# A change to a kernel

A Trainium2 kernel in Tile for eight cores. Each change is traced through the code before it is run; then its result is given, and at the end why.

## The inputs

From the reference program:

~~~python
kernel_name = 'mk_seq_preln_d2_jaxref_r8_dfd815'
~~~

The reference program's inputs, by name, type and shape, before any split over the cores:

~~~text
L0_attn_x: bfloat16 [1, 2048, 128]
L0_attn_Wq: bfloat16 [16, 128]
L0_attn_bq: bfloat16 [16]
L0_attn_Wk: bfloat16 [16, 128]
L0_attn_bk: bfloat16 [16]
L0_attn_Wv: bfloat16 [128, 128]
L0_attn_bv: bfloat16 [128]
L0_attn_gamma: bfloat16 [1]
L0_ffn_gate_w: bfloat16 [128, 64]
L0_ffn_gate_bias: bfloat16 [64]
L0_ffn_all_gate_proj: bfloat16 [64, 128, 96]
L0_ffn_all_up_proj: bfloat16 [64, 128, 96]
L0_ffn_all_down_proj: bfloat16 [64, 96, 128]
L0_ffn_sh_gate: bfloat16 [128, 192]
L0_ffn_sh_up: bfloat16 [128, 192]
L0_ffn_sh_down: bfloat16 [192, 128]
L1_attn_W_off: bfloat16 [128, 64]
L1_attn_b_off: bfloat16 [64]
L1_attn_W_attn: bfloat16 [128, 32]
L1_attn_b_attn: bfloat16 [32]
L1_attn_W_out: bfloat16 [128, 128]
L1_attn_b_out: bfloat16 [128]
L1_ffn_gate_w: bfloat16 [8, 128]
L1_ffn_gate_up_proj: bfloat16 [8, 1024, 128]
L1_ffn_down_proj: bfloat16 [8, 128, 512]
~~~

## The kernel

This version passes the check below. Parts that the changes do not touch are left out, as marked.

~~~python
import concourse.bass as bass
from concourse import mybir
F32 = mybir.dt.float32
F32R = mybir.dt.float32r
BF16 = mybir.dt.bfloat16
FP16 = mybir.dt.float16
I32 = mybir.dt.int32
AF = mybir.ActivationFunctionType
ALU = mybir.AluOpType
AX = mybir.AxisListType
ET = mybir.EngineType
EPS = 1e-5
def input_shard_spec():
    return {}
def kernel(tc, ins, outs):
    nc = tc.nc
    out = outs[0]
    V, S, T, G = nc.vector, nc.scalar, nc.tensor, nc.gpsimd
    x = ins["L0_attn_x"]
    with (
        tc.sbuf_pool(name="const", bufs=1) as cp,
        tc.sbuf_pool(name="work", bufs=2) as wp,
# ... lines 23 to 25 left out
    ):
        def big(shape=None):
            return pp.tile(shape or [128, 2, 512], F32, tag="big", bufs=3, name="big")
        def sm(shape, dt=F32):
            return pp.tile(shape, dt, tag="sm", bufs=2, name="sm")
        S.preload_act_table_set("natural_log_exp_and_others")
        pid = S.partition_id()
        xT = cp.tile([128, 1, 2048], BF16, name="xT")
        nc.sync.dma_start_transpose(xT[:], x[0, :, :])
        xo = cp.tile([128, 2, 128], BF16, name="xo")
        S.dma_start(out=xo[:], in_=x[0, bass.ds(pid * 256, 256), :].rearrange("(a p) d -> p a d", p=128))
        wqk = cp.tile([16, 2, 128], BF16, name="wqk")
        nc.sync.dma_start(out=wqk[:, 1, :], in_=ins["L0_attn_Wk"][:, :])
        nc.sync.dma_start(out=wqk[:, 0, :], in_=ins["L0_attn_Wq"][:, :])
        bqk = cp.tile([16, 2], BF16, name="bqk")
        nc.sync.dma_start(out=bqk[:, 1:2], in_=ins["L0_attn_bk"][:].unsqueeze(1))
        nc.sync.dma_start(out=bqk[:, 0:1], in_=ins["L0_attn_bq"][:].unsqueeze(1))
        wv = cp.tile([128, 128], BF16, name="wv")
        S.dma_start(out=wv[:], in_=ins["L0_attn_Wv"][:, :])
        oneb = cp.tile([128, 128], BF16, name="oneb")
        V.memset(oneb[:], 1.0)
        def warm(n):
            pw = sm([128, 128])
            for _ in range(n):
                T.matmul(pw[:], oneb[:], oneb[:], start=True, stop=True)
        warm(33)
        ones32 = cp.tile([128, 128], F32, name="ones32")
        G.memset(ones32[:], 1.0)
        id32 = cp.tile([128, 128], F32, name="id32")
        G.affine_select(id32[:], ones32[:], [[-1, 128]], ALU.is_equal, 0.0, base=0, channel_multiplier=1)
        wT = cp.tile([128, 2, 4, 32], BF16, name="wT")
        G.memset(wT[:], 0.0)
        rep = cp.tile([16, 4, 32], BF16, name="rep")
        G.memset(rep[:], 0.0)
        neg4 = cp.tile([128, 128], BF16, name="neg4")
        G.memset(neg4[:], 0.0)
        kz = cp.tile([128, 4, 512], BF16, name="kz")
        G.memset(kz[:], 0.0)
        Va = cp.tile([128, 16, 8, 17], BF16, name="Va")
        G.memset(Va[:, :, :, 16:17], 1.0)
        bvb = cp.tile([128, 128], BF16, name="bvb")
        G.dma_start(out=bvb[:], in_=ins["L0_attn_bv"][:].partition_broadcast(128))
        gam = cp.tile([128, 1], BF16, name="gam")
        G.dma_start(out=gam[:], in_=ins["L0_attn_gamma"][:].partition_broadcast(128))
        gwb = cp.tile([128, 64], BF16, name="gwb")
        G.dma_start(out=gwb[:], in_=ins["L0_ffn_gate_w"][:, :])
        gbb = cp.tile([128, 64], BF16, name="gbb")
        G.dma_start(out=gbb[:], in_=ins["L0_ffn_gate_bias"][:].partition_broadcast(128))
        gam32 = cp.tile([128, 1], F32, name="gam32")
        gw32 = cp.tile([128, 64], F32, name="gw32")
        gbb2 = cp.tile([128, 64], F32, name="gbb2")
        onec = cp.tile([128, 128], BF16, name="onec")
        V.memset(onec[:], 1.0 / 128)
        epst = cp.tile([128, 1], F32, name="epst")
        V.memset(epst[:], EPS)
        cmat = cp.tile([128, 128], BF16, name="cmat")
        V.tensor_scalar(cmat[:], id32[:], -1.0 / 128, None, ALU.add)
        idb = cp.tile([128, 128], BF16, name="idb")
        V.tensor_copy(idb[:], id32[:])
        V.tensor_copy(rep[:, :, 0:16], id32[0:16, 0:16].unsqueeze(1).broadcast_to([16, 4, 16]))
        idh = cp.tile([128, 128], FP16, name="idh")
        V.tensor_scalar(idh[:], id32[:], 4.0, None, ALU.mult)
        hmask = cp.tile([128, 8], F32, name="hmask")
        V.tensor_reduce(hmask[:], id32[:].rearrange("p (c a b) -> p a c b", c=4, b=2)[:, 0:8], AX.XY, ALU.add)
        hmB = cp.tile([128, 8, 128], BF16, name="hmB")
# ... lines 91 to 93 left out
        wqkc = cp.tile([16, 2, 128], BF16, name="wqkc")
        ws = sp.tile([16, 2], F32, name="ws")
# ... lines 96 to 99 left out
        wvc = cp.tile([128, 128], BF16, name="wvc")
        wvT = cp.tile([128, 128], BF16, name="wvT")
        wvs = sp.tile([128, 1], F32, name="wvs")
        sq = wp.tile([128, 2048], BF16, name="sq", tag="A", bufs=1)
        sqo = cp.tile([128, 256], BF16, name="sqo")
        xoT = cp.tile([128, 256], BF16, name="xoT")
# ... lines 106 to 110 left out
        pt = pp.tile([128, 256], BF16, tag="sm", bufs=2, name="pto")
        for hf in range(2):
# ... lines 113 to 124 left out
        lnk = wp.tile([128, 512], F32, name="lnk", tag="hid", bufs=4)
# ... lines 126 to 128 left out
        T.transpose(pt[:, 0, :], wqkc[:, 0, :], idb[0:16, 0:16])
        T.transpose(pt[:, 1, :], wqkc[:, 1, :], idb[0:16, 0:16])
        V.tensor_copy(wT[:, :, :, 0:16], pt[:].unsqueeze(2).broadcast_to([128, 2, 4, 16]))
        bqk32 = cp.tile([128, 2], F32, name="bqk32")
        V.tensor_scalar(bqk32[:, 0:1], kvv[:, 1, 0:1], sc, None, ALU.mult)
        V.tensor_copy(bqk32[:, 1:2], kvv[:, 1, 1:2])
        ptv = pp.tile([128, 128], BF16, tag="sm", bufs=2, name="ptv")
        T.transpose(ptv[:], wvc[:], idb[:])
        V.tensor_copy(wvT[:], ptv[:])
        kv = sm([128, 512])
# ... lines 139 to 143 left out
        lno = wp.tile([128, 256], F32, name="lno", tag="hid", bufs=4)
        S.activation(lno[:], bo2[:, 0, 0:256], AF.Ln, bias=epst[:])
        S.activation(lno[:], lno[:], AF.Exp, scale=-0.5)
        pv = sm([128, 16])
        for j in range(16):
            T.matmul(pv[:, j:j + 1], sq[:, j * 128:(j + 1) * 128], onec[:, 0:1], start=(j == 0), stop=(j == 15), skip_group_check=True)
        rc = cp.tile([128, 16], F32, name="rc")
        S.activation(rc[:], pv[:, 0:16], AF.Ln, bias=epst[:])
        S.activation(rc[:], rc[:], AF.Exp, scale=-0.5)
        kf = wp.tile([128, 512], F32, name="kf", tag="hid", bufs=4)
        V.tensor_tensor(kf[:], kv[:], lnk[:], ALU.mult)
        def kzw(c, act):
            rs = slice(32 * c, 32 * c + 16)
            if act:
                S.activation(kz[rs, c, :], kf[rs, :], AF.Identity, bias=bqk32[rs, 1:2])
            else:
                V.tensor_scalar(kz[rs, c, :], kf[rs, :], bqk32[rs, 1:2], None, ALU.add)
        kab = sp.tile([128, 1], F32, name="kab")
        V.tensor_reduce(kab[:], kf[:], AX.X, ALU.max, apply_absolute_value=True)
        bka = sp.tile([16, 1], F32, name="bka")
        V.scalar_tensor_tensor(bka[:], bqk32[0:16, 1:2], -1.0, bqk32[0:16, 1:2], ALU.mult, ALU.max)
        kzw(0, False)
        kzw(1, True)
        for c in (2, 3):
            G.tensor_scalar(kz[32 * c:32 * c + 16, c, :], kf[32 * c:32 * c + 16, :], bqk32[32 * c:32 * c + 16, 1:2], None, ALU.add)
        pk = sm([1, 128])
        T.transpose(pk[:], kab[:], id32[:])
        qf = wp.tile([128, 256], F32, name="qf", tag="hid", bufs=4)
        V.tensor_tensor(qf[:], bo2[:, 0, 256:512], lno[:], ALU.mult)
        qT = cp.tile([128, 256], BF16, name="qT")
        V.tensor_scalar(qT[:], qf[:], bqk32[:, 0:1], None, ALU.add)
        qz = cp.tile([128, 8, 256], BF16, name="qz")
        def q_blocks(hf):
            ms = slice(hf * 128, (hf + 1) * 128)
            V.tensor_tensor(qz[:, :, ms], hmB[:], qT[:, ms].unsqueeze(1).broadcast_to([128, 8, 128]), ALU.mult)
        kr = sp.tile([1, 32], F32, name="kr")
        V.tensor_reduce(kr[:], pk[:].rearrange("p (c r) -> p r c", c=4), AX.X, ALU.max)
        q_blocks(0)
        pk2 = sm([16, 1])
        T.matmul(pk2[:], kr[:, 0:16], ones32[0:1, 0:1], start=True, stop=True)
        warm(10)
        Cq = cp.tile([128, 8, 256], BF16, name="Cq")
        PATH_A = {0, 1}
        tiles = [(hf, nt) for hf in range(2) for nt in range(16)]
        st_ = {}
        def score(i):
            hf, nt = tiles[i]
            s = big()
            st_[i] = [s, None, None]
            c, j = divmod(nt, 4)
            for b in range(2):
                T.matmul(s[:, b, :], kz[:, c, j * 128:(j + 1) * 128], qz[:, 4 * b:4 * b + 4, hf * 128:(hf + 1) * 128], start=True, stop=True)
        def relu(i):
            hf, nt = tiles[i]
            s = st_[i][0]
            r = wp.tile([128, 2, 512], FP16, name="relu", tag="t2k", bufs=3)
            st_[i][1] = r
            if i in PATH_A:
                S.activation(r[:], s[:], AF.Relu)
            else:
                V.scalar_tensor_tensor(r[:].rearrange("p a (h m) -> p (a h) m", m=128), s[:].rearrange("p a (h m) -> p (a h) m", m=128), 0.0, Cq[:, :, hf * 128:(hf + 1) * 128], ALU.max, ALU.subtract)
        for i in range(3):
            score(i)
        relu(0)
        relu(1)
        kmx = sp.tile([16, 1], F32, name="kmx")
        V.tensor_scalar(kmx[:], pk2[:], bka[:], 1.25 * 1.02, ALU.add, ALU.mult)
        hk = cp.tile([16, 8, 128], BF16, name="hk")
        V.tensor_scalar(hk[:], hmB[0:16], kmx[:], None, ALU.mult)
        qa = cp.tile([16, 256], BF16, name="qa")
        V.scalar_tensor_tensor(qa[:], qT[0:16], -1.0, qT[0:16], ALU.mult, ALU.max)
        def shift(hf):
            ms = slice(hf * 128, (hf + 1) * 128)
            for k in range(2):
# ... lines 218 to 221 left out
                if hf == 0:
                    yield "V"
                    V.tensor_scalar(Cq[:, 4 * k:4 * k + 4, ms], b[:], -18.75, 13.0, ALU.add, ALU.max)
                else:
                    yield "A"
                    S.activation(Cq[:, 4 * k:4 * k + 4, ms], b[:], AF.Copy)
                    G.tensor_scalar(Cq[:, 4 * k:4 * k + 4, ms], Cq[:, 4 * k:4 * k + 4, ms], -18.75, 13.0, ALU.add, ALU.max)
        def q_second():
            yield "V"
            G.tensor_tensor(qz[:, :, 128:256], hmB[:], qT[:, 128:256].unsqueeze(1).broadcast_to([128, 8, 128]), ALU.mult)
        for _ in shift(0):
            pass
        warm(14)
        relu(2)
        def values(c):
            vr = sm([128, 4, 8, 16])
            for j in range(4):
                n = c * 4 + j
                T.matmul(vr[:, j].rearrange("p a b -> p (a b)"), xT[:, 0, n * 128:(n + 1) * 128], wvT[:], start=(j == 0), stop=(j == 3), skip_group_check=True)
            for j in range(4):
                n = c * 4 + j
                S.activation(Va[:, n, :, 0:16], vr[:, j], AF.Copy, scale=rc[:, n:n + 1])
        Wg = cp.tile([128, 6144], BF16, name="Wg")
        Wu = cp.tile([128, 6144], BF16, name="Wu")
        Wd = cp.tile([128, 48, 128], BF16, name="Wd")
        shg = cp.tile([128, 192], BF16, name="shg")
        shu = cp.tile([128, 192], BF16, name="shu")
        shd = cp.tile([96, 2, 128], BF16, name="shd")
        def weight_loads():
            q = nc.sync
            q.dma_start(out=shg[:], in_=ins["L0_ffn_sh_gate"][:, :])
            q.dma_start(out=shu[:], in_=ins["L0_ffn_sh_up"][:, :])
            q.dma_start(out=shd[:], in_=ins["L0_ffn_sh_down"][:, :].rearrange("(a p) d -> p a d", a=2))
            q.dma_start(out=Wg[:].rearrange("p (e h) -> p e h", h=96), in_=ins["L0_ffn_all_gate_proj"][:, :, :].rearrange("e d h -> d e h"))
            q.dma_start(out=Wu[:].rearrange("p (e h) -> p e h", h=96), in_=ins["L0_ffn_all_up_proj"][:, :, :].rearrange("e d h -> d e h"))
            q.dma_start(out=Wd[:], in_=ins["L0_ffn_all_down_proj"][:, :, :].rearrange("e h d -> (e h) d").rearrange("(p c) d -> p c d", c=48))
        gup = cp.tile([128, 1, 8192], BF16, name="gup")
        dnT = cp.tile([128, 4, 1024], BF16, name="dnT")
        woff = cp.tile([128, 64], BF16, name="woff")
        wat = cp.tile([128, 32], BF16, name="wat")
        boff = cp.tile([128, 96], BF16, name="boff")
        wout = cp.tile([128, 128], BF16, name="wout")
        boutb = cp.tile([128, 128], BF16, name="boutb")
        gw1 = cp.tile([8, 128], BF16, name="gw1")
        wcat = cp.tile([128, 64], BF16, name="wcat")
        wcc = cp.tile([128, 64], F32, name="wcc")
        bcat = cp.tile([128, 64], F32, name="bcat")
        g1T = cp.tile([128, 8], F32, name="g1T")
        wsum = cp.tile([128, 128], F32, name="wsum")
        iota16 = cp.tile([128, 32, 16], BF16, name="iota16")
        iota8 = cp.tile([128, 32, 8], BF16, name="iota8")
        m8c = cp.tile([128, 8], F32, name="m8c")
        blk = cp.tile([128, 8], F32, name="blk")
        sel = cp.tile([128, 8, 16], F32, name="sel")
        XB = cp.tile([128, 8, 8], F32, name="XB")
        def late_loads():
            q = nc.sync
            q.dma_start(out=woff[:], in_=ins["L1_attn_W_off"][:, :])
            q.dma_start(out=wat[:], in_=ins["L1_attn_W_attn"][:, :])
# ... lines 281 to 291 left out
            G.iota(iota16[:], [[0, 32], [1, 16]], base=0, channel_multiplier=0, allow_small_or_imprecise_dtypes=True)
            G.iota(iota8[:], [[0, 32], [1, 8]], base=0, channel_multiplier=0, allow_small_or_imprecise_dtypes=True)
        def late_consts():
            yield "P"
            p = sm([128, 192])
            T.matmul(p[:, 0:128], oneb[:], wout[:], start=True, stop=False, skip_group_check=True)
            T.matmul(p[:, 128:192], cmat[:], wcat[:], start=False, stop=True, skip_group_check=True)
            yield "V"
# ... lines 300 to 302 left out
            p2 = sm([128, 8], BF16)
            T.transpose(p2[:], gw1[:], idb[0:8, 0:8])
            yield "V"
            V.tensor_copy(g1T[:], p2[:])
            yield "V"
            V.tensor_reduce(m8c[:], id32[:].rearrange("p (q b) -> p b q", b=8), AX.X, ALU.add)
            yield "V"
            V.tensor_reduce(blk[:], id32[:].rearrange("p (j a) -> p j a", a=16), AX.X, ALU.add)
            yield "V"
            V.tensor_reduce(sel[:, 0, :], id32[:].rearrange("p (a b) -> p a b", b=8), AX.X, ALU.add)
            G.tensor_copy(sel[:, 1:8, :], sel[:, 0:1, :].broadcast_to([128, 7, 16]))
        base = cp.tile([128, 2, 128], F32, name="base")
        mhalf = cp.tile([128, 1], F32, name="mhalf")
        G.memset(mhalf[:], -0.5)
        def residual():
# ... lines 318 to 321 left out
            for hf in range(2):
                t = sp.tile([128, 128], F32, name="xnr")
# ... lines 324 to 329 left out
        def stats(src):
            st = sp.tile([128, 6], F32, name="bst")
            V.bn_stats(st[:], src)
            mv = sp.tile([128, 2], F32, name="mv")
            V.bn_aggr(mv[:], st[:])
            rs = sp.tile([128, 1], F32, name="rs")
            G.tensor_scalar(rs[:], mv[:, 1:2], EPS, None, ALU.add)
            G.tensor_tensor(rs[:], rs[:], mhalf[:], ALU.pow)
            return mv, rs
        x1 = cp.tile([128, 2, 128], F32, name="x1")
        xn1T = [cp.tile([128, 128], FP16, name=f"xn1T{hf}") for hf in range(2)]
        Mx = cp.tile([128, 2, 128], F32, name="Mx")
        Oacc = {}
        cnt = cp.tile([128, 2], F32, name="cnt")
        def post(hf, expset):
            O = Oacc[hf]
            yield "V"
            rec = sp.tile([128, 8], F32, name="rec")
            V.reciprocal(rec[:], O[:, :, 16])
            V.tensor_scalar(rec[:], rec[:], gam32[:], None, ALU.mult)
            yield "V"
            t = sp.tile([128, 8, 16], F32, name="ot")
            V.tensor_tensor(t[:], O[:, :, 0:16], rec[:].unsqueeze(2).broadcast_to([128, 8, 16]), ALU.mult)
            good = sp.tile([128, 8], F32, name="good")
            V.tensor_scalar(good[:], O[:, :, 16], 1e-30, None, ALU.is_ge)
            yield "V"
            V.tensor_tensor(x1[:, hf, :], t[:].rearrange("p a b -> p (a b)"), base[:, hf, :], ALU.add)
            yield "V"
            mv, rs = stats(x1[:, hf, :])
            V.tensor_reduce(cnt[:, hf:hf + 1], good[:], AX.X, ALU.add)
            yield "W"
            yield "V"
            xn = sp.tile([128, 128], F32, name="xn")
# ... lines 363 to 367 left out
            t32 = sp.tile([128, 128], F32, name="t32")
# ... lines 369 to 374 left out
            sc_ = sp.tile([128, 64], F32, name="sgs")
            bi = sp.tile([128, 64], F32, name="sgb")
            if expset:
                S.activation(sc_[:], lg[:], AF.Exp, scale=-1.0)
                yield "V"
                V.tensor_scalar(sc_[:], sc_[:], 1.0, None, ALU.add)
                V.reciprocal(sc_[:], sc_[:])
                yield "V"
                V.tensor_tensor(bi[:], sc_[:], gbb[:], ALU.add)
            else:
                S.activation(sc_[:], lg[:], AF.Tanh, scale=0.5)
                yield "V"
                V.tensor_tensor(bi[:], sc_[:], gbb2[:], ALU.add)
                V.tensor_scalar(sc_[:], sc_[:], 1.0, None, ALU.add)
            yield "V"
            m8 = sp.tile([128, 8], F32, name="m8")
            V.max(m8[:], bi[:])
            yield "V"
            mk = sp.tile([128, 64], F32, name="mk")
            ssum = sp.tile([128, 1], F32, name="ssum")
            V.scalar_tensor_tensor(mk[:], bi[:], m8[:, 5:6], sc_[:], ALU.is_ge, ALU.mult, accum_out=ssum[:])
            yield "V"
            V.tensor_scalar(ssum[:], ssum[:], 1e-20 if expset else 2e-20, None, ALU.add)
            V.reciprocal(ssum[:], ssum[:])
            yield "V"
            mk2 = sp.tile([128, 64, 2], F32, name="mk2")
            V.tensor_scalar(mk2[:], mk[:].unsqueeze(2).broadcast_to([128, 64, 2]), ssum[:], 2.5, ALU.mult, ALU.mult)
            yield "P"
            pm = sm([128, 128])
            T.transpose(pm[:], mk2[:].rearrange("p a b -> p (a b)"), id32[:])
            yield "A"
            S.activation(Mx[:, hf, :], pm[:], AF.Copy)
        flag = cp.tile([1, 1], I32, name="flag")
        fval = []
        def make_flag():
            yield "P"
            p = sm([1, 1])
            for j in range(2):
                T.matmul(p[:], ones32[:, 0:1], cnt[:, j:j + 1], start=(j == 0), stop=(j == 1))
            yield "V"
            V.tensor_copy(flag[:], p[:])
            yield "W"
            yield "W"
            yield "W"
            fval.append(nc.values_load(flag[:], engines=[ET.PE, ET.Activation, ET.DVE, ET.Pool, ET.SP], min_val=0, max_val=2048))
        def ident(i):
            hf, nt = tiles[i]
            s, r, _ = st_[i]
            for b in range(2):
                T.matmul(s[:, b, :], idh[:], r[:, b, :], start=False, stop=True, skip_group_check=True)
                if i in PATH_A:
                    T.matmul(s[:, b, :], neg4[:], Cq[:, 4 * b:4 * b + 4, hf * 128:(hf + 1) * 128], start=False, stop=True, skip_group_check=True)
        def expo(i):
            s = st_[i][0]
            P = wp.tile([128, 8, 128], BF16, name="P", tag="p2k", bufs=3)
            S.activation(P[:].rearrange("p a b -> p (a b)"), s[:].rearrange("p a b -> p (a b)"), AF.Exp)
            st_[i][2] = P
        def av(i):
            hf, nt = tiles[i]
            if nt == 0:
                Oacc[hf] = sm([128, 8, 17])
            P = st_[i][2]
            for h in range(8):
                T.matmul(Oacc[hf][:, h, :], P[:, h, :], Va[:, nt, h, :], start=(nt == 0 and h == 0), stop=(nt == 15), skip_group_check=True)
        late_loads()
        weight_loads()
        side = []
        def pump(tag, n=1):
            while n and side:
                head = side[0]
                if head[1] is None:
                    head[1] = next(head[0], "")
                if not head[1]:
                    side.pop(0)
                    continue
                if head[1] != tag:
                    return
                head[1] = next(head[0], "")
                n -= 1
        def add(*gens):
            side.extend([g, None] for g in gens)
        def flush():
            while side:
                pump(side[0][1] or "")
        values(0)
        add(q_second(), shift(1), residual())
        for i in range(33):
            if i < 32:
                ident(i)
                expo(i)
                if i > 6:
                    pump("A")
            if i == 0:
                values(1)
            if 3 <= i + 2 < 32:
                score(i + 2)
                if i > 6:
                    pump("P")
                relu(i + 2)
                if i > 6:
                    pump("V", 1 if i < 16 else 2)
            pump("W")
            if i >= 1:
                av(i - 1)
            if i in (2, 5):
                values(2 if i == 2 else 3)
            elif i == 16:
                add(post(0, True))
        flush()
        x2 = cp.tile([128, 2, 128], F32, name="x2")
        x3 = cp.tile([128, 2, 128], F32, name="x3")
        ob = cp.tile([128, 2, 128], BF16, name="ob")
        x0row = cp.tile([1, 128], F32, name="x0row")
        x0all = cp.tile([1, 8, 128], F32, name="x0all")
        x2b = cp.tile([128, 2, 128], F32, name="x2b")
        facc = {}
        l1out = {}
        def gu0(hf, g):
            b = big([128, 2, 4, 128])
            n, rows = (4, 128) if g else (2, 96)
            for j in range(n):
                for s, W, Wsh in ((0, Wg, shg), (1, Wu, shu)):
                    lhs = W[:].rearrange("p (r c) -> p c r", c=48)[:, (g - 1) * 4 + j, :] if g else Wsh[:, j * 96:(j + 1) * 96]
                    T.matmul(b[0:rows, s, j, :], lhs, xn1T[hf][:], start=(j == 0), stop=(j == n - 1), skip_group_check=True)
            return b
        POOL_G = {1, 2, 3, 5, 6, 7, 9, 10, 11}
        def act0(hf, g, b):
            n, rows = (4, 128) if g else (2, 96)
            t = wp.tile([128, 4, 128], F32, name="silu", tag="t2k", bufs=3)
            S.activation(t[0:rows, 0:n], b[0:rows, 0, 0:n], AF.Silu)
            return t
        def mid0(hf, g, b, t):
            n, rows = (4, 128) if g else (2, 96)
            h = wp.tile([128, 4, 128], FP16, name="hid", tag="hid", bufs=4)
            if g == 0:
                V.tensor_tensor(h[0:rows, 0:n], b[0:rows, 1, 0:n], t[0:rows, 0:n], ALU.mult)
            else:
                v = wp.tile([128, 4, 128], F32, name="vv", tag="p2k", bufs=3)
                V.tensor_tensor(v[:], b[:, 1], t[:], ALU.mult)
                eng = G if g in POOL_G else V
                eng.tensor_tensor(h[:], v[:], Mx[:, hf, :].unsqueeze(1).broadcast_to([128, 4, 128]), ALU.mult)
            return h
        def dn0(hf, g, h):
            n, rows = (4, 128) if g else (2, 96)
            if g == 0:
                facc[hf] = sm([128, 128])
            for j in range(n):
                rhs = Wd[:, (g - 1) * 4 + j, :] if g else shd[:, j, :]
                T.matmul(facc[hf][:], h[0:rows, j, :], rhs, start=(g == 0 and j == 0), stop=(g == 12 and j == n - 1), skip_group_check=True)
            if g == 12:
                if hf == 0:
                    V.tensor_tensor(x2[:, hf, :], x1[:, hf, :], facc[hf][:], ALU.add)
                else:
                    add(l1_chain(hf))
        def gu1(hf, e):
            b = big([128, 2, 4, 128])
            tb = l1out[hf][0]
            for s in range(2):
                for j in range(4):
                    c0 = e * 1024 + s * 512 + j * 128
                    T.matmul(b[:, s, j, :], gup[:, 0, c0:c0 + 128], tb[:], start=(j == 0), stop=(j == 3), skip_group_check=True)
            return b
        def act1(hf, e, b):
            t = wp.tile([128, 4, 128], F32, name="silu", tag="t2k", bufs=3)
            S.activation(t[:], b[:, 0], AF.Silu)
            return t
        def mid1(hf, e, b, t):
            h = wp.tile([128, 4, 128], FP16, name="hid1", tag="hid", bufs=4)
            V.tensor_tensor(h[:], b[:, 1], t[:], ALU.mult)
            return h
        def dn1(hf, e, h):
            if e % 4 == 0:
                facc[hf] = sm([128, 4, 128])
            a = facc[hf]
            for j in range(4):
                T.matmul(a[:, e % 4, :], h[:, j, :], dnT[:, j, e * 128:(e + 1) * 128], start=(e % 4 == 0 and j == 0), stop=(e % 4 == 3 and j == 3), skip_group_check=True)
            if e % 4 == 3:
                cb = l1out[hf][1]
                for k in range(4):
                    ee = e - 3 + k
                    res = x3[:, hf, :] if ee == 0 else facc[("r", hf)]
                    nres = ob[:, hf, :] if ee == 7 else sp.tile([128, 128], F32, name="res")[:]
                    V.scalar_tensor_tensor(nres, a[:, k, :], cb[:, ee:ee + 1], res, ALU.mult, ALU.add)
                    facc[("r", hf)] = nres
        fns = {0: (gu0, act0, mid0, dn0), 1: (gu1, act1, mid1, dn1)}
        def stream(units, lag, nv):
            n = len(units)
            bs, ts, hs = {}, {}, {}
            g = a = m = d = 0
            def call(f, k, *args):
                layer, hf, e = units[k]
                return fns[layer][f](hf, e, *args)
            def feed():
                nonlocal g
                while g < n and g < m + 3 and (units[g][0] == 0 or units[g][1] in l1out):
                    bs[g] = call(0, g)
                    g += 1
            while d < n:
                feed()
                did = False
                while a < g and a <= m + 1:
                    ts[a] = call(1, a, bs[a])
                    a += 1
                pump("A", 2)
                if m < a:
                    hs[m] = call(2, m, bs.pop(m), ts.pop(m))
                    m += 1
                    did = True
                pump("V", nv)
                pump("W")
                feed()
                while d < m and (m - d > lag or not did or (m < n and units[m][0] == 1 and units[d][0] == 0)):
                    call(3, d, hs.pop(d))
                    d += 1
                    did = True
                pump("P", 2)
        ccx = {}
        def l1_chain(hf):
# ... lines 593 to 600 left out
            t32 = sp.tile([128, 128], F32, name="t32")
            S.activation(t32[:], pt[:], AF.Copy)
            if hf == 0:
                yield "V"
                V.tensor_scalar(x0row[:], x2[0:1, hf, :], mv[0:1, 0:1], rs[0:1, :], ALU.subtract, ALU.mult)
                with tc.collective(replica_groups=[list(range(8))], shared_outs=[x0all[:]], sems=1) as cc:
                    (recv,) = cc.sems
                    cc.remote_dma_broadcast_einops(x0all[:], x0row[:], remote_sem=recv, repeat="R p f -> S p R f")
                    cc.wait_inc(recv, 16, acquire=[x0all[:]])
            yield "P"
            zp = sm([128, 64])
            T.matmul(zp[:], t32[:], wcc[:], start=True, stop=True)
            G.tensor_tensor(x2b[:, hf, :], x2[:, hf, :], boutb[:], ALU.add)
            yield "V"
            z = sp.tile([128, 64], F32, name="z")
            V.scalar_tensor_tensor(z[:], zp[:], rs[:], bcat[:], ALU.mult, ALU.add)
            lg = z[:, 32:64].rearrange("p (h q) -> p h q", q=4)
            yield "V"
            mx = sp.tile([128, 8], F32, name="mx")
            V.tensor_reduce(mx[:], lg, AX.X, ALU.max)
            off = sp.tile([128, 32], F32, name="off")
            V.tensor_scalar(off[:], z[:, 0:32], -128.0, 127.0, ALU.max, ALU.min)
            yield "V"
            d = sp.tile([128, 8, 4], F32, name="dd")
            V.tensor_tensor(d[:], lg, mx[:].unsqueeze(2).broadcast_to([128, 8, 4]), ALU.subtract)
            a = sp.tile([128, 32], F32, name="ia")
            V.scalar_tensor_tensor(a[:], off[:], -1.0, off[:], ALU.mult, ALU.max)
            yield "V"
            sg = sp.tile([128, 32], F32, name="sg")
            V.tensor_scalar(sg[:], off[:], 0.0, -2.0, ALU.is_lt, ALU.mult)
            ii = sp.tile([128, 32], I32, name="ii")
            V.tensor_copy(ii[:], a[:])
            yield "V"
            gt = sp.tile([128, 32], F32, name="gt")
            V.tensor_tensor(gt[:], ii[:], a[:], ALU.is_gt)
            yield "V"
            fl = sp.tile([128, 32], F32, name="fl")
            V.tensor_tensor(fl[:], ii[:], gt[:], ALU.subtract)
            yield "V"
            i2 = sp.tile([128, 32], I32, name="i2")
            V.scalar_tensor_tensor(i2[:], sg[:], 1.0, fl[:], ALU.add, ALU.mult)
            yield "V"
            ih = sp.tile([128, 32], I32, name="ih")
            V.tensor_scalar(ih[:], i2[:], 120, 3, ALU.bitwise_and, ALU.logical_shift_right)
            il = sp.tile([128, 32], I32, name="il")
            V.tensor_scalar(il[:], i2[:], 7, None, ALU.bitwise_and)
            yield "V"
            fh = sp.tile([128, 32], BF16, name="fh")
            V.tensor_copy(fh[:], ih[:])
            flb = sp.tile([128, 32], BF16, name="flb")
            V.tensor_copy(flb[:], il[:])
            yield "V"
            H = wp.tile([128, 32, 16], BF16, name="H16", bufs=1)
            V.tensor_tensor(H[:], iota16[:], fh[:].unsqueeze(2).broadcast_to([128, 32, 16]), ALU.is_equal)
            yield "P"
            pq = sm([128, 512])
            pH = pq[:, 0:256].bitcast(BF16)
            for c in range(4):
                T.transpose(pH[:, c * 128:c * 128 + 128], H[:, 8 * c:8 * c + 8, :].rearrange("p j a -> p (j a)"), idb[:])
            if hf == 0:
                T.matmul(pq[:, 256:320], x0all[0:1, 0, :], ones32[0:1, 0:64], start=True, stop=True)
            yield "A"
            th = sp.tile([128, 8, 4], F32, name="th")
            S.activation(th[:], d[:], AF.Tanh, scale=0.5)
            HT = wp.tile([128, 4, 128], F32, name="HT", bufs=1)
            S.activation(HT[:].rearrange("p a b -> p (a b)"), pH, AF.Copy)
            yield "V"
            if hf == 0:
                x8 = sp.tile([128, 8, 8], F32, name="x8")
                V.tensor_tensor(x8[:], pq[:, 256:320].rearrange("p (a b) -> p a b", b=8), m8c[:].unsqueeze(1).broadcast_to([128, 8, 8]), ALU.mult)
            de = sp.tile([128, 8, 4], F32, name="de")
            V.tensor_scalar(de[:], th[:], -1.0, 1.0, ALU.mult, ALU.add)
            L = wp.tile([128, 32, 8], F32, name="L8", bufs=1)
            V.tensor_tensor(L[:], iota8[:], flb[:].unsqueeze(2).broadcast_to([128, 32, 8]), ALU.is_equal)
            yield "V"
            V.reciprocal(de[:], de[:])
            yield "V"
            e = sp.tile([128, 8, 4], F32, name="ee")
            V.scalar_tensor_tensor(e[:], th[:], 1.0, de[:], ALU.add, ALU.mult)
            if hf == 0:
                yield "P"
                p = sm([128, 8, 8])
                T.matmul(p[:].rearrange("p a b -> p (a b)"), sel[:].rearrange("p a b -> p (a b)"), x8[:].rearrange("p a b -> p (a b)"), start=True, stop=True)
            yield "V"
            V.tensor_reduce(mx[:], e[:], AX.X, ALU.add)
            yield "V"
            V.reciprocal(mx[:], mx[:])
            yield "V"
            w = sp.tile([128, 32], F32, name="wsm")
            V.tensor_tensor(w[:].rearrange("p (h q) -> p h q", q=4), e[:], mx[:].unsqueeze(2).broadcast_to([128, 8, 4]), ALU.mult)
            yield "V"
            V.tensor_tensor(L[:], L[:], w[:].unsqueeze(2).broadcast_to([128, 32, 8]), ALU.mult)
            if hf == 0:
                V.tensor_tensor(XB[:], p[:], blk[:].unsqueeze(2).broadcast_to([128, 8, 8]), ALU.mult)
            yield "P"
            pg = sm([128, 32, 8])
            for c in range(4):
                T.matmul(pg[:, 8 * c:8 * c + 8, :], HT[:, c, :], XB[:], start=(c == 0), stop=(c == 3), skip_group_check=True)
            yield "V"
            s_ = sp.tile([128, 1], F32, name="s_")
# ... lines 701 to 707 left out
            xn = sp.tile([128, 128], F32, name="xn")
# ... lines 709 to 713 left out
            tb = sp.tile([128, 128], FP16, name="xn3T")
            V.tensor_copy(tb[:], pt[:])
            l1out[hf] = [tb, None]
            t32 = sp.tile([128, 128], F32, name="t32")
            S.activation(t32[:], pt[:], AF.Copy)
            yield "P"
            lg = sm([128, 8])
            T.matmul(lg[:], t32[:], g1T[:], start=True, stop=True)
            yield "V"
            l = sp.tile([128, 8], F32, name="l8")
            V.tensor_copy(l[:], lg[:])
            yield "V"
            m8 = sp.tile([128, 8], F32, name="m8")
            V.max(m8[:], l[:])
            yield "V"
            b = sp.tile([128, 1], F32, name="b1")
            V.tensor_scalar(b[:], m8[:, 0:1], m8[:, 1:2], -0.5, ALU.add, ALU.mult)
            yield "A"
            th = sp.tile([128, 8], F32, name="th8")
            S.activation(th[:], l[:], AF.Tanh, bias=b[:])
            yield "V"
            V.tensor_scalar(th[:], th[:], 0.5, 0.5, ALU.mult, ALU.add)
            yield "V"
            cb = sp.tile([128, 8], F32, name="cb")
            V.scalar_tensor_tensor(cb[:], l[:], m8[:, 1:2], th[:], ALU.is_ge, ALU.mult)
            l1out[hf][1] = cb
        S.preload_act_table_set("silu_and_others")
        add(post(1, False), make_flag(), late_consts())
        stream([(0, 0, g) for g in range(13)], 2, 3)
        flush()
        with tc.If(fval[0] < 2048):
            kzf = kz[:].rearrange("p a b -> p (a b)")
            for hf in range(2):
                ms = slice(hf * 128, (hf + 1) * 128)
                with tc.For_i(0, 8) as h:
                    m2 = sp.tile([128, 2], F32, name="m2")
                    for k in range(2):
                        b = big()
                        for j in range(2):
                            T.matmul(b[:, j, :], qz[:, bass.ds(h, 1), ms], kz[:, 2 * k + j, :], start=True, stop=True)
                        V.tensor_reduce(m2[:, k:k + 1], b[:], AX.XY, ALU.max)
                    m1 = sp.tile([128, 1], F32, name="m1")
                    V.tensor_tensor(m1[:], m2[:, 0:1], m2[:, 1:2], ALU.max)
                    m0 = sp.tile([128, 1], F32, name="m0")
                    V.tensor_scalar(m0[:], m1[:], 0.0, None, ALU.max)
                    V.scalar_tensor_tensor(m1[:], m1[:], 0.25, m0[:], ALU.mult, ALU.add)
                    dg = sp.tile([128, 128], F32, name="dg")
                    V.tensor_scalar(dg[:], id32[:], m1[:], None, ALU.mult)
                    b = big()
                    T.matmul(b[:, 0, 0:128], ones32[:], dg[:], start=True, stop=True)
                    V.tensor_copy(Cq[:, bass.ds(h, 1), ms].rearrange("p a b -> p (a b)"), b[:, 0, 0:128])
            for hf in range(2):
                ms = slice(hf * 128, (hf + 1) * 128)
                O = sm([128, 8, 17])
                Oacc[hf] = O
                T.matmul(O[:], neg4[32:64, :], Va[32:64, 0], start=True, stop=True)
                with tc.For_i(0, 16) as nt:
# ... lines 771 to 773 left out
                    r = wp.tile([128, 2, 512], FP16, name="relu", tag="t2k", bufs=3)
                    V.scalar_tensor_tensor(r[:].rearrange("p a (h m) -> p (a h) m", m=128), b[:].rearrange("p a (h m) -> p (a h) m", m=128), 0.0, Cq[:, :, ms], ALU.max, ALU.subtract)
                    for k in range(2):
                        T.matmul(b[:, k, :], idh[:], r[:, k, :], start=False, stop=True, skip_group_check=True)
                    P = wp.tile([128, 8, 128], BF16, name="P", tag="p2k", bufs=3)
# ... lines 779 to 784 left out
            dn0(0, 0, mid0(0, 0, b, act0(0, 0, b)))
            with tc.For_i(0, 12) as g:
                b = big([128, 2, 4, 128])
                for k, W in ((0, Wg), (1, Wu)):
                    for j in range(4):
                        lhs = W[:].rearrange("p (r c) -> p c r", c=48)[:, bass.ds(g * 4 + j, 1), :]
                        T.matmul(b[:, k, j, :], lhs, xn1T[0][:], start=(j == 0), stop=(j == 3), skip_group_check=True)
                h = mid0(0, 1, b, act0(0, 1, b))
                for j in range(4):
                    T.matmul(facc[0][:], h[:, j, :], Wd[:, bass.ds(g * 4 + j, 1), :], start=False, stop=True, skip_group_check=True)
            V.tensor_tensor(x2[:, 0, :], x1[:, 0, :], facc[0][:], ALU.add)
        add(l1_chain(0))
        stream([(0, 1, g) for g in range(13)] + [(1, 0, e) for e in range(8)] + [(1, 1, e) for e in range(8)], 2, 6)
        oall = cp.tile([128, 8, 2, 128], BF16, name="oall")
        with tc.collective(replica_groups=[list(range(8))], shared_outs=[oall[:]], sems=1) as cc:
            (recv,) = cc.sems
            cc.remote_dma_broadcast_einops(oall[:], ob[:], remote_sem=recv, repeat="R p a f -> S p R a f")
            cc.wait_inc(recv, 16, acquire=[oall[:]])
        nc.sync.dma_start(out=out[0, :, :].rearrange("(r a p) d -> p r a d", r=8, p=128), in_=oall[:])
~~~

## The check

Each version is built for the chip and then run in the instruction-level simulator with its race detector on. The run must end, and the outputs must be finite and agree with the reference within bounds. A version can fail by a data race, a semaphore race, a deadlock, NaN or inf, wrong values, a read of memory that it has not written, or a refusal by the build. The simulator fills memory that was never written with NaN and refuses most reads of bytes that still belong to an earlier tile. Tile gives a tile its slot at its first write; tiles of one tag take their slots in the order in which the code first writes them, while other ready work may be reordered; a deadlock over slots is found when the kernel is built.

## Change 1, to the kernel above

~~~diff
--- before.py
+++ after.py
@@ -269,7 +269,7 @@
         g1T = cp.tile([128, 8], F32, name="g1T")
         wsum = cp.tile([128, 128], F32, name="wsum")
         iota16 = cp.tile([128, 32, 16], BF16, name="iota16")
-        iota8 = cp.tile([128, 32, 8], BF16, name="iota8")
+        iota8 = cp.tile([128, 32, 8], F32, name="iota8")
         m8c = cp.tile([128, 8], F32, name="m8c")
         blk = cp.tile([128, 8], F32, name="blk")
         sel = cp.tile([128, 8, 16], F32, name="sel")
@@ -472,7 +472,7 @@
                     pump("P")
                 relu(i + 2)
                 if i > 6:
-                    pump("V", 1 if i < 16 else 2)
+                    pump("V", 2 if 16 < i < 24 else 1)
             pump("W")
             if i >= 1:
                 av(i - 1)
@@ -489,8 +489,13 @@
         x2b = cp.tile([128, 2, 128], F32, name="x2b")
         facc = {}
         l1out = {}
+        filling = [0]
+        def fill(b):
+            for _ in range(filling[0]):
+                T.matmul(b[:, 0].rearrange("p a b -> p (a b)"), oneb[:], Wg[:, 0:512], start=True, stop=True)
         def gu0(hf, g):
             b = big([128, 2, 4, 128])
+            fill(b)
             n, rows = (4, 128) if g else (2, 96)
             for j in range(n):
                 for s, W, Wsh in ((0, Wg, shg), (1, Wu, shu)):
@@ -528,6 +533,7 @@
                     add(l1_chain(hf))
         def gu1(hf, e):
             b = big([128, 2, 4, 128])
+            fill(b)
             tb = l1out[hf][0]
             for s in range(2):
                 for j in range(4):
@@ -542,6 +548,13 @@
             h = wp.tile([128, 4, 128], FP16, name="hid1", tag="hid", bufs=4)
             V.tensor_tensor(h[:], b[:, 1], t[:], ALU.mult)
             return h
+        oall = cp.tile([128, 2, 8, 128], BF16, name="oall")
+        def share(hf):
+            with tc.collective(replica_groups=[list(range(8))], shared_outs=[oall[:, hf]], sems=1) as cc:
+                (recv,) = cc.sems
+                cc.remote_dma_broadcast_einops(oall[:, hf], ob[:, hf, :], remote_sem=recv, repeat="R p f -> S p R f")
+                cc.wait_inc(recv, 16, acquire=[oall[:, hf]])
+            nc.sync.dma_start(out=out[0, :, :].rearrange("(r a p) d -> a p r d", r=8, p=128)[hf], in_=oall[:, hf])
         def dn1(hf, e, h):
             if e % 4 == 0:
                 facc[hf] = sm([128, 4, 128])
@@ -554,8 +567,15 @@
                     ee = e - 3 + k
                     res = x3[:, hf, :] if ee == 0 else facc[("r", hf)]
                     nres = ob[:, hf, :] if ee == 7 else sp.tile([128, 128], F32, name="res")[:]
-                    V.scalar_tensor_tensor(nres, a[:, k, :], cb[:, ee:ee + 1], res, ALU.mult, ALU.add)
+                    if hf == 0:
+                        sc1 = sp.tile([128, 128], F32, name="sc1", bufs=4)
+                        S.activation(sc1[:], a[:, k, :], AF.Copy, scale=cb[:, ee:ee + 1])
+                        G.tensor_tensor(nres, sc1[:], res, ALU.add)
+                    else:
+                        V.scalar_tensor_tensor(nres, a[:, k, :], cb[:, ee:ee + 1], res, ALU.mult, ALU.add)
                     facc[("r", hf)] = nres
+                if e == 7:
+                    share(hf)
         fns = {0: (gu0, act0, mid0, dn0), 1: (gu1, act1, mid1, dn1)}
         def stream(units, lag, nv):
             n = len(units)
@@ -615,30 +635,38 @@
             z = sp.tile([128, 64], F32, name="z")
             V.scalar_tensor_tensor(z[:], zp[:], rs[:], bcat[:], ALU.mult, ALU.add)
             lg = z[:, 32:64].rearrange("p (h q) -> p h q", q=4)
-            yield "V"
             mx = sp.tile([128, 8], F32, name="mx")
             V.tensor_reduce(mx[:], lg, AX.X, ALU.max)
+            yield "V"
             off = sp.tile([128, 32], F32, name="off")
             V.tensor_scalar(off[:], z[:, 0:32], -128.0, 127.0, ALU.max, ALU.min)
-            yield "V"
             d = sp.tile([128, 8, 4], F32, name="dd")
             V.tensor_tensor(d[:], lg, mx[:].unsqueeze(2).broadcast_to([128, 8, 4]), ALU.subtract)
+            yield "V"
             a = sp.tile([128, 32], F32, name="ia")
             V.scalar_tensor_tensor(a[:], off[:], -1.0, off[:], ALU.mult, ALU.max)
-            yield "V"
             sg = sp.tile([128, 32], F32, name="sg")
             V.tensor_scalar(sg[:], off[:], 0.0, -2.0, ALU.is_lt, ALU.mult)
+            yield "V"
             ii = sp.tile([128, 32], I32, name="ii")
             V.tensor_copy(ii[:], a[:])
+            yield "A"
+            th = sp.tile([128, 8, 4], F32, name="th")
+            S.activation(th[:], d[:], AF.Tanh, scale=0.5)
             yield "V"
             gt = sp.tile([128, 32], F32, name="gt")
             V.tensor_tensor(gt[:], ii[:], a[:], ALU.is_gt)
+            de = sp.tile([128, 8, 4], F32, name="de")
+            V.tensor_scalar(de[:], th[:], -1.0, 1.0, ALU.mult, ALU.add)
             yield "V"
             fl = sp.tile([128, 32], F32, name="fl")
             V.tensor_tensor(fl[:], ii[:], gt[:], ALU.subtract)
+            V.reciprocal(de[:], de[:])
             yield "V"
             i2 = sp.tile([128, 32], I32, name="i2")
             V.scalar_tensor_tensor(i2[:], sg[:], 1.0, fl[:], ALU.add, ALU.mult)
+            e = sp.tile([128, 8, 4], F32, name="ee")
+            V.scalar_tensor_tensor(e[:], th[:], 1.0, de[:], ALU.add, ALU.mult)
             yield "V"
             ih = sp.tile([128, 32], I32, name="ih")
             V.tensor_scalar(ih[:], i2[:], 120, 3, ALU.bitwise_and, ALU.logical_shift_right)
@@ -647,49 +675,39 @@
             yield "V"
             fh = sp.tile([128, 32], BF16, name="fh")
             V.tensor_copy(fh[:], ih[:])
-            flb = sp.tile([128, 32], BF16, name="flb")
+            flb = sp.tile([128, 32], F32, name="flb32")
             V.tensor_copy(flb[:], il[:])
             yield "V"
             H = wp.tile([128, 32, 16], BF16, name="H16", bufs=1)
             V.tensor_tensor(H[:], iota16[:], fh[:].unsqueeze(2).broadcast_to([128, 32, 16]), ALU.is_equal)
             yield "P"
-            pq = sm([128, 512])
-            pH = pq[:, 0:256].bitcast(BF16)
+            pq = sm([128, 4, 128], BF16)
             for c in range(4):
-                T.transpose(pH[:, c * 128:c * 128 + 128], H[:, 8 * c:8 * c + 8, :].rearrange("p j a -> p (j a)"), idb[:])
-            if hf == 0:
-                T.matmul(pq[:, 256:320], x0all[0:1, 0, :], ones32[0:1, 0:64], start=True, stop=True)
+                T.transpose(pq[:, c, :], H[:, 8 * c:8 * c + 8, :].rearrange("p j a -> p (j a)"), idb[:])
             yield "A"
-            th = sp.tile([128, 8, 4], F32, name="th")
-            S.activation(th[:], d[:], AF.Tanh, scale=0.5)
             HT = wp.tile([128, 4, 128], F32, name="HT", bufs=1)
-            S.activation(HT[:].rearrange("p a b -> p (a b)"), pH, AF.Copy)
-            yield "V"
-            if hf == 0:
-                x8 = sp.tile([128, 8, 8], F32, name="x8")
-                V.tensor_tensor(x8[:], pq[:, 256:320].rearrange("p (a b) -> p a b", b=8), m8c[:].unsqueeze(1).broadcast_to([128, 8, 8]), ALU.mult)
-            de = sp.tile([128, 8, 4], F32, name="de")
-            V.tensor_scalar(de[:], th[:], -1.0, 1.0, ALU.mult, ALU.add)
-            L = wp.tile([128, 32, 8], F32, name="L8", bufs=1)
-            V.tensor_tensor(L[:], iota8[:], flb[:].unsqueeze(2).broadcast_to([128, 32, 8]), ALU.is_equal)
-            yield "V"
-            V.reciprocal(de[:], de[:])
-            yield "V"
-            e = sp.tile([128, 8, 4], F32, name="ee")
-            V.scalar_tensor_tensor(e[:], th[:], 1.0, de[:], ALU.add, ALU.mult)
+            S.activation(HT[:], pq[:], AF.Copy)
+            yield "V"
+            V.tensor_reduce(mx[:], e[:], AX.X, ALU.add)
+            V.reciprocal(mx[:], mx[:])
             if hf == 0:
                 yield "P"
                 p = sm([128, 8, 8])
-                T.matmul(p[:].rearrange("p a b -> p (a b)"), sel[:].rearrange("p a b -> p (a b)"), x8[:].rearrange("p a b -> p (a b)"), start=True, stop=True)
-            yield "V"
-            V.tensor_reduce(mx[:], e[:], AX.X, ALU.add)
-            yield "V"
-            V.reciprocal(mx[:], mx[:])
+                T.matmul(p[:].rearrange("p a b -> p (a b)"), x0all[0:1, 0, :], ones32[0:1, 0:64], start=True, stop=True)
             yield "V"
             w = sp.tile([128, 32], F32, name="wsm")
             V.tensor_tensor(w[:].rearrange("p (h q) -> p h q", q=4), e[:], mx[:].unsqueeze(2).broadcast_to([128, 8, 4]), ALU.mult)
-            yield "V"
-            V.tensor_tensor(L[:], L[:], w[:].unsqueeze(2).broadcast_to([128, 32, 8]), ALU.mult)
+            L = wp.tile([128, 32, 8], F32, name="L8", bufs=1)
+            eng = G if hf else V
+            eng.tensor_tensor(L[:], iota8[:], flb[:].unsqueeze(2).broadcast_to([128, 32, 8]), ALU.is_equal)
+            if hf == 0:
+                x8 = sp.tile([128, 8, 8], F32, name="x8")
+                V.tensor_tensor(x8[:], p[:], m8c[:].unsqueeze(1).broadcast_to([128, 8, 8]), ALU.mult)
+                yield "P"
+                p = sm([128, 8, 8])
+                T.matmul(p[:].rearrange("p a b -> p (a b)"), sel[:].rearrange("p a b -> p (a b)"), x8[:].rearrange("p a b -> p (a b)"), start=True, stop=True)
+                yield "V"
+            eng.tensor_tensor(L[:], L[:], w[:].unsqueeze(2).broadcast_to([128, 32, 8]), ALU.mult)
             if hf == 0:
                 V.tensor_tensor(XB[:], p[:], blk[:].unsqueeze(2).broadcast_to([128, 8, 8]), ALU.mult)
             yield "P"
@@ -794,10 +812,5 @@
                     T.matmul(facc[0][:], h[:, j, :], Wd[:, bass.ds(g * 4 + j, 1), :], start=False, stop=True, skip_group_check=True)
             V.tensor_tensor(x2[:, 0, :], x1[:, 0, :], facc[0][:], ALU.add)
         add(l1_chain(0))
+        filling[0] = 1
         stream([(0, 1, g) for g in range(13)] + [(1, 0, e) for e in range(8)] + [(1, 1, e) for e in range(8)], 2, 6)
-        oall = cp.tile([128, 8, 2, 128], BF16, name="oall")
-        with tc.collective(replica_groups=[list(range(8))], shared_outs=[oall[:]], sems=1) as cc:
-            (recv,) = cc.sems
-            cc.remote_dma_broadcast_einops(oall[:], ob[:], remote_sem=recv, repeat="R p a f -> S p R a f")
-            cc.wait_inc(recv, 16, acquire=[oall[:]])
-        nc.sync.dma_start(out=out[0, :, :].rearrange("(r a p) d -> p r a d", r=8, p=128), in_=oall[:])
~~~

### Trace

1. Hunks in order.
 - (a) `iota8` goes from BF16 to F32, adding 512 B per partition.
 - (b) The V pump in the attention loop becomes 2 only for 16 < i < 24, else 1.
 - (c) `fill(b)`, one matmul into `b[:, 0]` of a `big` tile, is added in `gu0` and `gu1`, counted by `filling[0]`.
 - (d) `oall` becomes [128, 2, 8, 128] and is made earlier. `share(hf)` holds one collective and one output DMA per half.
 - (e) For hf == 0, `dn1` combines by ACT (`sc1`, 4 buffers) and Pool. `share(hf)` runs at e == 7.
 - (f) `l1_chain`: the softmax moves earlier, `flb` becomes F32, `pq` shrinks to BF16 [128, 4, 128], the x0 product gets its own `sm` tile `p`, and L goes to Pool for hf == 1.
 - (g) `filling[0] = 1` is set before the second stream, and the tail collective is removed.

2. Hunk (b): can work arrive too late? Tile 16 is scored at i = 14 and needs `qz[:, :, 128:256]`; `relu(16)` needs the second half of `Cq`. The count changes only at i = 16 and for i >= 24, so `q_second` and `shift(1)` are pumped as before. `post(0, True)` joins at the end of i = 16. At i = 17 the count is 2, as it was, and those pumps precede `av(16)`, which takes `Oacc[1]`. What remains later is run by `flush()`, before `S.preload_act_table_set("silu_and_others")`, so the Exp of `post(0)` stays in its set. For `sm` (2 slots), `Oacc[1]` holds one and `post(0)` uses the other in its own unchanged order. Parts of `post`, `residual` and `shift` are left out.

3. Hunk (c): shapes and banks. `b` is 2*4*128*4 = 4096 B, two banks, and `b[:, 0]` is exactly the first bank, 512 fp32. The operands are `oneb` [128, 128] and `Wg[:, 0:512]`, both BF16 in SBUF. `oneb` is memset at the start, and `Wg` is filled by `weight_loads()`, called before the loop. Both are written before the first fill.

4. Does the fill's sum leak into the real product? In `gu0` the first matmul at j = 0, s = 0 has `start=(j == 0)`. By the Trainium skill's PSUM page this clears the bits of the whole bank over the quadrants written. j = 1, 2, 3 then overwrite their columns. For g = 0 only 96 rows are written, three whole quadrants, and the readers take `b[0:rows, 0, 0:n]`; quadrant 3 is never read. In `gu1`, s = 0 goes j = 0..3 with a start at j = 0 over all 128 rows. Bank 1 is not touched by the fill. Fill and product both run on TensorE, where that skill's TensorE page says matmuls start and complete in program order. ACT reads `b` only after the last of them, through Tile's dependencies. No stale sum survives.

5. When does it run? In the first stream and in the `If`, `filling[0]` is 0. In the second it is 1, so each of the 29 units gets one fill, and no `big` tile is added; `g < m + 3` still keeps three.

6. Hunk (d): index mapping. Old row = r*256 + a*128 + p. The new view `(r a p) d -> a p r d` indexed `[hf]` gives [128, 8, 128] with the same rows, and `oall[:, hf]` is [128, 8, 128]. `R p f -> S p R f` from `ob[:, hf, :]` [128, 128] has the same form as the `x0all` broadcast. All 2 x 8 blocks are written.

7. Are the two collectives ordered and are the bytes disjoint? `share(0)` covers `oall[:, 0]` and `share(1)` covers `oall[:, 1]`, 2048 B each per partition. `ob[:, 0]` is complete when `share(0)` is emitted, since k = 3 at e = 7 gives ee = 7 and writes it just above. The later V write goes to `ob[:, 1]`, so it cannot overwrite bytes a remote DMA may still be reading. Each collective has its own `sems=1`, its own `wait_inc(recv, 16, acquire=...)`, and the output DMA reads the acquired range. The removed tail took only its own wait with it, and each half carries a replacement. All eight cores trace the same order: x0all, share(0), share(1). Work needed to reach `share(0)` does not depend on `share(1)`, so no cross-core cycle shows. How the builder treats a sliced `shared_outs` is not stated.

8. Hunk (e): legality. ACT reads PSUM `a[:, k, :]` with a [128, 1] SBUF scale and writes SBUF. Pool then reads `sc1` and `res`, both SBUF, and writes F32 or BF16 SBUF, so Pool has no PSUM operand. At ee = 0, `res` is `x3[:, 0, :]`, whose write lies in the left-out part of the chain. `sc1` takes 4 x 512 = 2048 B; e = 3 fills four slots and e = 7 reuses them after the four Pool adds. Those adds wait only for `sc1` and the previous `res`. `res` needs two slots, which the old V chain needed equally because it reads one while writing the next.

9. Can `sm` slots deadlock? `facc[0]` at e = 0 is read at e = 3 by ACT, and at e = 4 a new tile is taken with its old readers already emitted. The other slot serves `l1_chain(1)`. The danger is `facc[1]` of layer 0, read inside `l1_chain(1)`, while `l1_chain(0)` still wants `sm`. Phase count for hf = 0 after `zp`, with pumps A2, V6, W, P2 per trip:
 - Trip 1: four V.
 - Trip 2: A, six V, P (`pq`).
 - Trip 3: A, V, P (`p`).
 - Trip 4: V, P (second `p`).
 - Trip 5: V, P (`pg`).

 The old order reached `pg` on trip 4. The delay is one trip. `dn1(0, 0)` needs m - d > 2, hence m = 16, while 13 layer-0 units come first, so the printed phases leave several trips of room. For hf = 1, `pg` comes on trip 3 instead of 4.

10. Within the chain, each `sm` tile is read before the next: `pq` by HT, the first `p` by `x8`, the second by `XB`. `x8` is emitted before the rebind of `p`. One slot suffices beside `facc`.

11. Hunk (f): values. `d` follows the max in `mx` and is written before `th`; `de`, its reciprocal and `e` follow in order. `mx` is overwritten by the sum only after `d` has read it, and Tile tracks that. `(1 + th)/(1 - th)` is unchanged. `flb32` is written from `il` before L. `iota8` and `flb` are both F32 holding 0..7, so equality is exact.

12. Operands. `pq` is 1024 B in one bank; the four transposes write BF16 from BF16 into aligned 256 B runs. HT and `pq` have equal shapes. The x0 product has K = 1, M = 128, N = 64 in fp32, as before. `x8` takes one PSUM input. For hf = 1 the two Pool ops on L use SBUF only, and each core rereads its own partitions. The Trainium skill does not say whether Pool accepts `is_equal` in `tensor_tensor`; `G.tensor_tensor` already carries `ALU.pow` and mult.

13. Space: growth is about 2.7 KB; the large printed tiles sum to well under 170 KB of about 208 KB.

14. Weighing: no certain fault was found. The riskiest new access is the split broadcast into `oall[:, hf]`, closed by `cc.wait_inc(recv, 16, acquire=[oall[:, hf]])`. After it come the Pool compare and slot pacing through left-out phases. The forecast is a pass, with residual doubt on builder behaviour.

Verdict before the run: it passes the check (chance of passing: 80 in 100).

### Result

The version was refused by the build.

~~~text
AssertionError: tensor_tensor on nc.gpsimd: is_equal with in0 dt.float32, in1 dt.float32 and out dt.float32 has no Pool-engine datapath: with a floating-point out the Pool engine runs only pow, or add, subtract and mult on floating-point inputs (neuron-cc: NCC_IBIR766 "the Pool engine only supports pow/add/subtract/mult for float TensorTensor", or NCC_IXCG966 / NCC_IXCG083 when in0 is a 32- or 64-bit integer); use nc.vector.tensor_tensor
~~~

## Trying a fix

The message refuses a `tensor_tensor` on `nc.gpsimd` whose op is `is_equal`, with in0, in1 and out all `dt.float32`. With a float output a `tensor_tensor` on Pool runs only pow, or add, subtract and mult on floating-point inputs. In `l1_chain`, change 1 adds `eng = G if hf else V` and sends `eng.tensor_tensor(L[:], iota8[:], flb[:]...)` through it. `iota8`, `flb` and `L` are all F32 now, so the match comes at hf == 1; at hf == 0 `eng` is V. Step 12 left the question open and argued from pow and mult, which are on the permitted list. A repair must keep this `tensor_tensor` compare off Pool. VectorE ran it before, so only that line moves. The later product of `L` and `w` is a float mult and may stay on Pool. The other printed `G.tensor_tensor` calls use pow, mult or add.

~~~diff
--- before.py
+++ after.py
@@ -700,5 +700,5 @@
             L = wp.tile([128, 32, 8], F32, name="L8", bufs=1)
             eng = G if hf else V
-            eng.tensor_tensor(L[:], iota8[:], flb[:].unsqueeze(2).broadcast_to([128, 32, 8]), ALU.is_equal)
+            V.tensor_tensor(L[:], iota8[:], flb[:].unsqueeze(2).broadcast_to([128, 32, 8]), ALU.is_equal)
             if hf == 0:
                 x8 = sp.tile([128, 8, 8], F32, name="x8")
~~~

The compare runs on VectorE in both halves, where the engine accepts it, and Pool keeps only the float mult. Tile tracks the new write on V followed by the read and write of `L` on Pool. No tile, slot or byte is added. What remains is what the refusal may have hidden: the broadcast into the slice `oall[:, hf]`, the earlier collective among the unit work, and `sm` slot pacing through left-out lines. None shows a definite fault, so a pass is likely. Chance of passing: 82 in 100.

The patched version passed the check.

The run confirms that the compare was what the build refused, and that the rest of the change passes beside it; the patched version was not run on a chip. The patch cures the fault. It gives up running the compare on Pool for hf == 1, while the mult on `L` stays on Pool. No run tested the split broadcast, the fill or the new combine in `dn1` alone. The printed code shows no other place to mend.

## Why change 1 failed

The rule that decides the case comes from the message: a `tensor_tensor` with a floating-point output runs on Pool only for pow, or for add, subtract and mult on floating-point inputs. The engine, the operation and the dtypes of each call decide, whatever the schedule. Before the change the compare was issued as `V.tensor_tensor` for both halves, and that kept it legal.

On a chip. The build refuses this version, so no program exists and nothing reaches a chip.

The trace in hindsight. Step 12 went wrong. It reached the right instruction, but let pow and mult, which Pool already ran, stand in for a compare. The printed code gave a warning short of proof: the printed `G.tensor_tensor` calls carry only mult, add and pow, and both printed `is_equal` `tensor_tensor` compares sat on `V`. The one `ALU.is_equal` printed on Pool before the change is in `G.affine_select`, a different instruction. Step 14 ranked the compare below the split broadcast, though an unsupported operation is refused under every schedule; the broadcast stands unchanged in the patched version, which passed.

Step 7 gave each half's `wait_inc` the role of a wait. It only declares the count, and later accesses of the buffers in `acquire=` wait; the output DMA reads that range, so the conclusion holds.

To carry over. When a change moves a `tensor_tensor` to Pool, check its operation against the ones Pool runs for those dtypes: with a floating-point output the message allows only pow, or add, subtract and mult on floating-point inputs. Other operations already on Pool say nothing about a compare.
